# A change to a kernel

A Trainium2 kernel in raw Bass. Each change is traced through the code before it is run; then its result is given, and at the end why.

## The inputs

From the reference program:

~~~python
kernel_name = 'mk_seq_preln_d1_jaxref_r8_37098c'
_drawn_inputs = setup_inputs
def setup_inputs(seed: int=0):
    np.random.seed(seed)
    _w = jnp.asarray
    def _L0_attn_setup():
        import jax, jax.numpy as jnp
        import numpy as np
        D_MODEL = 128
        N_HEADS = 16
        WINDOW = 32
        SEQ = 512
        BATCH = 1
        NEG_INF = -1e+30
        key = jax.random.key(seed)
        ks = jax.random.split(key, 5)
        scale = 0.02
        inp = {'x': jax.random.normal(ks[0], (BATCH, SEQ, D_MODEL), jnp.float32)}
        for i, name in enumerate(['Wq', 'Wk', 'Wv', 'Wo']):
            inp[name] = jax.random.normal(ks[1 + i], (D_MODEL, D_MODEL), jnp.float32) * scale
        for name in ['bq', 'bk', 'bv', 'bo']:
            inp[name] = jnp.zeros((D_MODEL,), jnp.float32)
        return inp
    _L0_attn_in = _L0_attn_setup()
    def _L0_ffn_setup():
        import jax, jax.numpy as jnp
        import numpy as np
        LORA_DIM = 16
        LORA_TOKEN_INDEX = 1
        B, S, D, H = (4, 256, 128, 512)
        key = jax.random.key(seed)
        ks = jax.random.split(key, 6)
        x = jax.random.normal(ks[0], (B, S, D), dtype=jnp.float32)
        W1 = jax.random.normal(ks[1], (H, D), dtype=jnp.float32) * 0.02
        b1 = jnp.zeros((H,), dtype=jnp.float32)
        W2 = jax.random.normal(ks[2], (D, H), dtype=jnp.float32) * 0.02
        b2 = jnp.zeros((D,), dtype=jnp.float32)
        scale = jnp.asarray(0.001, dtype=jnp.float32)
        return {'x': x, 'W1': W1, 'b1': b1, 'W2': W2, 'b2': b2, 'scale': scale}
    _L0_ffn_in = _L0_ffn_setup()
    _d = {'L0_attn_x': _L0_attn_in['x'], 'L0_attn_Wq': _L0_attn_in['Wq'], 'L0_attn_bq': _L0_attn_in['bq'], 'L0_attn_Wk': _L0_attn_in['Wk'], 'L0_attn_bk': _L0_attn_in['bk'], 'L0_attn_Wv': _L0_attn_in['Wv'], 'L0_attn_bv': _L0_attn_in['bv'], 'L0_attn_Wo': _L0_attn_in['Wo'], 'L0_attn_bo': _L0_attn_in['bo'], 'L0_ffn_W1': _L0_ffn_in['W1'], 'L0_ffn_b1': _L0_ffn_in['b1'], 'L0_ffn_W2': _L0_ffn_in['W2'], 'L0_ffn_b2': _L0_ffn_in['b2'], 'L0_ffn_scale': _L0_ffn_in['scale']}
    _x0 = _d['L0_attn_x']
    _d['L0_attn_x'] = jax.random.normal(jax.random.fold_in(jax.random.key(seed), 1), (1, 2048, 128), dtype=_x0.dtype)
    del _x0
    return _d
def setup_inputs(seed=0):
    import zlib
    import numpy as np
    out = dict(_drawn_inputs(seed))
    spreads = {'L0_attn_bq': (0.0, 0.8),
     'L0_attn_bk': (0.0, 0.8),
     'L0_attn_bv': (0.0, 0.383),
     'L0_attn_bo': (0.0, 0.1),
     'L0_ffn_b1': (0.0, 0.323),
     'L0_ffn_b2': (0.0, 0.1)}
    factors = {'L0_attn_Wq': 8.0, 'L0_attn_Wk': 8.0, 'L0_attn_Wv': 6.297}
    for name, (base, spread) in spreads.items():
        noise = np.random.default_rng([zlib.crc32(name.encode()), seed]).standard_normal(out[name].shape)
        drawn = base * np.exp(spread * noise) if base else spread * noise
        out[name] = jnp.asarray(drawn.astype(out[name].dtype))
    for name, factor in factors.items():
        out[name] = (out[name] * factor).astype(out[name].dtype)
    return out
~~~

## The kernel

This version passes the check below. Parts that the changes do not touch are left out, as marked.

~~~python
from contextlib import ExitStack
import concourse.bass as bass
from concourse import mybir
from concourse.alu_op_type import AluOpType as ALU
ACT = mybir.ActivationFunctionType
F32 = mybir.dt.float32
BF16 = mybir.dt.bfloat16
U32 = mybir.dt.uint32
AX = mybir.AxisListType
P = 128
D = 128
HEADS, HD = 16, 8
GH = 4
NG = HEADS // GH
WIN = 32
CHUNK = 256
BLOCKS = CHUNK // WIN
TILES = CHUNK // P
UNITS = 4
UB = BLOCKS // UNITS
KW = CHUNK + WIN
VC = GH * HD + GH
SLOTS = 8
# ... lines 24 to 26 left out
HID = 512
HC = HID // P
LORA_AT = 1
FT = 4
FC = FT * P
def block_kernel(nc, x, Wq, bq, Wk, bk, Wv, bv, Wo, bo, W1, b1, W2, b2, scale, out):
    S = x.shape[1]
    NT = S // P
    NCH = S // CHUNK
    SUPER = NCH // 2
    SU = 2 * UNITS
    NU = SUPER * SU
    NF = S // FC
    x_t = x.rearrange("a (t p) d -> p (a t) d", p=P)
    out_t = out.rearrange("a (t p) d -> p (a t) d", p=P)
    with ExitStack() as ctx:
        def sb(name, shape, dt=F32):
            return ctx.enter_context(nc.sbuf_tensor(name, shape, dt))
        def two(name, shape, dt=F32):
            return [sb(f"{name}{i}", shape, dt) for i in range(2)]
        def bank(name):
            return ctx.enter_context(nc.psum_tensor(name, [P, 512], F32))
        def sem(name):
            return ctx.enter_context(nc.semaphore(name))
        x_sb = sb("x_sb", [P, NT, D])
        x_bo = sb("x_bo", [P, NT, D])
        x1 = sb("x1", [P, NT, D])
        wq, wk, wv, wo = (sb(n, [P, D]) for n in ("wq", "wk", "wv", "wo"))
        w1 = sb("w1", [P, HC, D])
        w2 = sb("w2", [P, HID])
        w1T = sb("w1T", [P, HID])
        w2T = sb("w2T", [P, HC, D])
        scale_c = sb("scale_c", [P, 1])
        bias_rows = sb("bias_rows", [3 + HC, P])
        bias_cols = sb("bias_cols", [P, 3 + HC])
        bqc, bkc, bvc = (bias_cols[:, i:i + 1] for i in range(3))
        b1c = bias_cols[:, 3:]
        bo_row, b2_row = (sb(n, [P, D]) for n in ("bo_row", "b2_row"))
        ident = sb("ident", [P, P])
        ident_bf = sb("ident_bf", [P, P], BF16)
        shift = sb("shift", [P, P])
        pick = sb("pick", [P, 2 * HC])
        ones = sb("ones", [P, P])
        half = sb("half", [P, NT])
        band = sb("band", [2 * WIN, 2, WIN], BF16)
        select = sb("select", [2 * WIN, 2, NG, WIN], BF16)
        one_hot = sb("one_hot", [P, CHUNK], BF16)
        stats1 = sb("stats1", [P, NT, 6])
        mv1 = sb("mv1", [P, NT, 2])
        var1 = sb("var1", [P, NT])
        rstd1 = sb("rstd1", [P, NT])
        xn = two("xn", [P, TILES, D])
        xT = two("xT", [P, CHUNK])
        rest = sb("rest", [P, 2, CHUNK])
        q_parts = two("q_parts", [P, SLOTS, CHUNK], BF16)
        k_parts = two("k_parts", [P, SLOTS, KW], BF16)
        QS = two("QS", [P, 2, NG, GH, CHUNK], BF16)
# ... lines 84 to 97 stand in the diff
        xn2 = two("xn2", [P, FT, D])
        x2T = two("x2T", [P, FC])
        pair1 = sb("pair1", [P, HC, D])
        pair2 = sb("pair2", [P, HC, HC, D // HC])
        hidden = two("hidden", [P, HC, FC])
        y = two("y", [P, FT, D])
        bank_s = [bank("bank_s0"), bank("bank_s1")]
        bank_o = [bank("bank_o0"), bank("bank_o1")]
        bank_t, bank_qk, bank_v, bank_w = (bank(n) for n in ("bank_t", "bank_qk", "bank_v", "bank_w"))
        q_scr, k_scr = (
            [nc.dram_tensor(f"{n}_scr{i}", (2 * NG, GH * HD, SLOTS // 2, width), BF16).ap() for i in range(2)]
            for n, width in (("q", CHUNK), ("k", KW)))
        x_first, x_rest, w_in = sem("x_first"), sem("x_rest"), sem("w_in")
        x_second = sem("x_second")
        w_first, bias_ps, bias_done = sem("w_first"), sem("bias_ps"), sem("bias_done")
        consts, zeroed, zeroed_pool = sem("consts"), sem("zeroed"), sem("zeroed_pool")
        one_hot_set, q_set, slots_ps, slots_set = (
            sem(n) for n in ("one_hot_set", "q_set", "slots_ps", "slots_set"))
# ... lines 116 to 130 stand in the diff
            sem(n) for n in ("even_ps", "pairs_done", "update_ps", "weff_done"))
        h_ps, hidden_done, y_ps, x1b_done, y_done = (
# ... lines 133 to 145 stand in the diff
                body(turn)
            body(SUPER - 1)
        def is_last(turn):
            return isinstance(turn, int) and turn == SUPER - 1
        block = ctx.enter_context(nc.Block())
        @block.sync
        def _(sp):
            sp.dma_start(x_sb[:, 0:TILES], x_t[:, 0:TILES]).then_inc(x_first, 16)
            for dst, src in ((bias_rows[0:1], bq.unsqueeze(0)), (bias_rows[1:2], bk.unsqueeze(0)),
                             (bias_rows[2:3], bv.unsqueeze(0)), (bias_rows[3:], b1.rearrange("(c p) -> c p", p=P)),
                             (wq[:], Wq), (wk[:], Wk), (wv[:], Wv)):
                sp.dma_start(dst, src).then_inc(w_first, 16)
            sp.dma_start(x_sb[:, TILES:2 * TILES], x_t[:, TILES:2 * TILES]).then_inc(x_second, 16)
            sp.dma_start(x_sb[:, 2 * TILES:], x_t[:, 2 * TILES:]).then_inc(x_rest, 16)
            for dst, src in ((w1[:], W1.rearrange("(c p) d -> p c d", p=P)), (w2[:], W2), (wo[:], Wo),
                             (bo_row[:], bo.partition_broadcast(P)), (b2_row[:], b2.partition_broadcast(P)),
                             (scale_c[:], scale.partition_broadcast(P))):
# ... lines 163 to 185 stand in the diff
                for b in range(2):
                    restack(turn, b)
            for f in range(NF):
                sp.wait_ge(y_done, f + 1)
                sp.dma_start(out_t[:, f * FT:(f + 1) * FT], y[f % 2][:]).then_inc(stored[f % 2], 16)
            for b in range(2):
                sp.wait_ge(stored[b], 16 * NF // 2)
        @block.gpsimd
        def _(pool):
# ... lines 195 to 214 stand in the diff
                                        ALU.add).then_inc(x_bo_done, 1)
            nc.gpsimd.memset(ones[:], 1.0).then_inc(zeroed, 1)
            pool.wait_ge(zeroed, 1)
            nc.gpsimd.affine_select(out=ident[:], in_=ones[:], compare_op=ALU.is_equal, fill=0.0, base=0,
                                    pattern=[[-1, P]], channel_multiplier=1).then_inc(consts, 1)
            nc.gpsimd.memset(half[:], -0.5).then_inc(zeroed, 1)
            nc.gpsimd.affine_select(out=ident_bf[:], in_=ones[:], compare_op=ALU.is_equal, fill=0.0, base=0,
                                    pattern=[[-1, P]], channel_multiplier=1).then_inc(consts, 1)
            nc.gpsimd.memset(k_parts[0][:, 0:MASK, 0:WIN], 0.0).then_inc(zeroed, 1)
            nc.gpsimd.memset(k_parts[0][:, MASK:, 0:WIN], NEG).then_inc(zeroed, 1)
# ... lines 225 to 228 left out
            for s in range(2):
                nc.gpsimd.affine_select(out=select[:, s], in_=ones[0:2 * WIN, :].rearrange("p (g r) -> p g r", g=NG),
                                        compare_op=ALU.is_equal, fill=0.0, base=-s, pattern=[[0, NG], [-2, WIN]],
# ... lines 232 to 235 left out
                                        base=0, pattern=[[-1, WIN]], channel_multiplier=1).then_inc(consts, 1)
            pool.wait_ge(consts, 6)
            for kind, fill in ((0, NEG), (1, 0.0)):
                nc.gpsimd.affine_select(out=band[:, kind], in_=band[:, kind], compare_op=ALU.is_gt, fill=fill,
                                        base=WIN, pattern=[[1, WIN]], channel_multiplier=-1).then_inc(consts, 1)
            pool.wait_ge(consts, 8)
# ... lines 242 to 248 stand in the diff
            for b in range(2):
                for hh in range(GH):
                    ge(pool, v_set, GH * b + hh)
# ... lines 252 to 259 stand in the diff
                                    base=-(LORA_AT + 1), pattern=[[-2, 2 * HC]],
                                    channel_multiplier=1).then_inc(consts, 1)
            ln1_rstd(4, 4 * TILES, NT)
# ... lines 263 to 282 stand in the diff
                pe.wait_ge(w_in, 16 * N_W)
                for c in range(HC):
                    nc.tensor.transpose(bank_s[0][:, c * P:(c + 1) * P], w1[:, c], ident[:])
                for c in range(HC):
                    mm = nc.tensor.transpose(bank_s[1][:, c * P:(c + 1) * P], w2[:, c * P:(c + 1) * P], ident[:])
                mm.then_inc(wT_ps, 1)
            def turn_x(c, b):
                pe.wait_ge(xn_done, c + 1)
                ge(pe, xT_done, c)
                for t in range(TILES):
                    mm = nc.tensor.transpose(bank_t[:, t * P:(t + 1) * P], xn[b][:, t], ident[:])
                mm.then_inc(xT_ps, 1)
            def project(c, b):
                pe.wait_ge(xT_done, c + 1)
                ge(pe, rest_done, c)
                nc.tensor.matmul(bank_qk[:, 0:CHUNK], wq[:], xT[b][:], start=True, stop=True)
                nc.tensor.matmul(bank_qk[:, CHUNK:], wk[:], xT[b][:], start=True, stop=True).then_inc(qk_ps, 1)
            def project_v(c, b):
                ge(pe, v_done, c)
                for t in range(TILES):
                    mm = nc.tensor.matmul(bank_v[:, t * D:(t + 1) * D], xT[b][:, t * P:(t + 1) * P], wv[:],
                                          start=True, stop=True)
                mm.then_inc(v_ps, 1)
            def mask_slots():
                pe.wait_ge(consts, 8)
                one_hot_cols = ident_bf[0:2 * WIN, 0:2 * WIN].rearrange("p (e q) -> p q e", e=2).unsqueeze(2)
                band_cols = band[:].unsqueeze(1)
                for s in range(2):
                    pick_rows = select[:, s].rearrange("p g r -> p (g r)")
                    nc.tensor.matmul(bank_o[0][:, s * CHUNK:(s + 1) * CHUNK].rearrange("p (q n e) -> p q n e", q=WIN, e=2),
                                     pick_rows, one_hot_cols.to_broadcast([2 * WIN, WIN, BLOCKS // 2, 2]),
                                     start=True, stop=True)
                    mm = nc.tensor.matmul(bank_o[1][:, s * CHUNK:(s + 1) * CHUNK].rearrange(
                        "p (n e q) -> p n e q", q=WIN, e=2), pick_rows,
                        band_cols.to_broadcast([2 * WIN, BLOCKS // 2, 2, WIN]), start=True, stop=True)
                mm.then_inc(slots_ps, 1)
            def scores(turn, s):
                k, b, u = SU * turn + s, s // UNITS, s % UNITS
                if u == 0:
                    pe.wait_ge(stacked[b], STACKS * turn + STACKS)
                ge(pe, probs_done, k - 1)
                for i in range(UB):
                    j = UB * u + i
                    for g in range(NG):
                        dst = bank_s[s % 2][:, (i * NG + g) * 2 * WIN:(i * NG + g + 1) * 2 * WIN]
                        for o in range(2):
                            mm = nc.tensor.matmul(dst, QS[b][:, o, g].rearrange("p h t -> p (h t)")[:, j::BLOCKS],
                                                  KS[b][:, o, g, j * WIN:(j + 2) * WIN],
                                                  start=(i == 0 and g == 0 and o == 0), stop=False,
                                                  skip_group_check=True)
                mm.then_inc(s_ps, 1)
# ... lines 334 to 343 stand in the diff
                if u == 0:
                    c = 2 * turn + b
                    pe.wait_ge(v_done, c + 1)
                if s % 2 == 0:
                    ge(pe, att_done, (SU // 2) * turn + s // 2 - 1)
                pe.wait_ge(probsT_done, k + 1)
                o = bank_o[(s // 2) % 2]
                for i in range(UB):
                    j = UB * u + i
                    q = j % (P // WIN)
                    for g in range(NG):
                        for w in range(2):
                            mm = nc.tensor.matmul(o[q * WIN:(q + 1) * WIN, g * VC:(g + 1) * VC],
                                                  probsT[s % 2][:, i, g, w, :], V[b][:, j + w, g, :],
                                                  start=(w == 0), stop=(w == 1))
                mm.then_inc(pv_ps, 1)
            def turn_x2(f):
                pe.wait_ge(xn2_done, f + 1)
                ge(pe, x2T_done, f)
                for t in range(FT):
                    mm = nc.tensor.transpose(bank_t[:, t * P:(t + 1) * P], xn2[f % 2][:, t], ident[:])
                mm.then_inc(x2T_ps, 1)
            bank_h = [bank_s[0], bank_s[1], bank_o[0], bank_o[1]]
            bank_y = [bank_qk, bank_v]
            def up(f, c):
                pe.wait_ge(x2T_done, f + 1)
                ge(pe, hidden_done, HC * (f - 1) + c + 1)
                nc.tensor.matmul(bank_h[c][:], w1T[:, c * P:(c + 1) * P], x2T[f % 2][:],
                                 start=True, stop=True).then_inc(h_ps, 1)
            def even_tokens():
                nc.tensor.matmul(bank_qk[:, 0:D], shift[:], xn2[0][:, 0], start=True, stop=True).then_inc(even_ps, 1)
            def weight_update():
                pe.wait_ge(pairs_done, 2 * HC)
# ... lines 377 to 381 left out
            def turn_att(tile, odd):
                pe.wait_ge(att_done, tile + 1)
                ge(pe, x1_done, tile)
                nc.tensor.transpose(bank_w[:, 0:P], att[odd][:], ident[:]).then_inc(attT_ps, 1)
            def out_proj(tile):
                pe.wait_ge(attT_done, tile + 1)
                nc.tensor.matmul(bank_w[:, P:2 * P], attT[:], wo[:], start=True, stop=True).then_inc(wo_ps, 1)
            def step(turn, s, last):
                b, u = s // UNITS, s % UNITS
                first = isinstance(turn, int) and turn == 0
                tiles = SU // 2
# ... lines 393 to 419 left out
                if last and s == 9:
                    pe.wait_ge(weff_done, 2)
                    pe.wait_ge(probs_done, NU)
                    up(0, 0)
                    up(0, 1)
                if last and s == 10:
                    pe.wait_ge(att_done, NT - 1)
                    up(0, 2)
                if last and s == 12:
                    pe.wait_ge(att_done, NT)
# ... lines 430 to 433 left out
            nc.tensor.transpose(bank_v[:, 0:3 + HC], bias_rows[:], ident[0:3 + HC, 0:3 + HC]).then_inc(bias_ps, 1)
# ... lines 435 to 444 left out
            pe.wait_ge(slots_set, 4)
            scores(0, 0)
            turns(pe, body)
            for s in range(SU, SU + 6):
                step(SUPER - 1, s, True)
            def down(f):
                pe.wait_ge(hidden_done, HC * (f + 1))
                ge(pe, y_done, f - 1)
                for t in range(FT):
                    for c in range(HC):
                        mm = nc.tensor.matmul(bank_y[f % 2][:, t * D:(t + 1) * D],
                                              hidden[f % 2][:, c, t * P:(t + 1) * P], w2T[:, c],
                                              start=(c == 0), stop=(c == HC - 1))
                mm.then_inc(y_ps, 1)
            for f in range(1, NF + 1):
                if f < NF:
                    for c in range(HC):
                        up(f, c)
                if f + 1 < NF:
# ... lines 464 to 466 left out
        def _(act):
            def ident_act(dst, src, **kw):
                return nc.scalar.activation(dst, src, ACT.Identity, **kw)
            def copy_xT(c, b):
                act.wait_ge(xT_ps, c + 1)
                ge(act, v_ps, c - 1)
                ident_act(xT[b][:], bank_t[:, 0:CHUNK]).then_inc(xT_done, 1)
            def high(turn, b):
# ... lines 475 to 487 stand in the diff
                if half_ == 0:
                    act.wait_ge(v_ps, c + 1)
                    ge(act, pv_ps, UNITS * (c - 1))
                    if isinstance(turn, int) and turn == 0:
                        act.wait_ge(v_set, GH * (b + 1))
                    if not (isinstance(turn, int) and turn == 0 and b == 0):
                        act.wait_ge(v_done, c)
                        ident_act(V[b][:, 0], V[1 - b][:, BLOCKS])
                blocks = P // WIN
                for q in range(2 * half_, 2 * half_ + 2):
                    for hh in range(GH):
                        dst = V[b][hh * WIN:(hh + 1) * WIN, 1 + q::blocks, :, hh * HD:(hh + 1) * HD]
                        src = bank_v[q * WIN:(q + 1) * WIN, 0:TILES * D].rearrange(
                            "p (t g h d) -> p t g h d", t=TILES, g=NG, h=GH)[:, :, :, hh]
                        cp = ident_act(dst, src)
                if half_ == 1:
                    cp.then_inc(v_done, 1)
            def softmax_exp(turn, s):
                k = SU * turn + s
                act.wait_ge(centred_ps, k + 1)
                ge(act, probsT_done, k - 1)
                nc.scalar.activation(probs[s % 2][:], bank_s[s % 2][:], ACT.Exp,
                                     scale=float(HD) ** -0.5).then_inc(probs_done, 1)
            def copy_attT(tile):
                act.wait_ge(attT_ps, tile + 1)
                ge(act, wo_ps, tile)
                ident_act(attT[:], bank_w[:, 0:P], bias=bvc).then_inc(attT_done, 1)
            def set_slots(b):
                ident_act(q_parts[b][:, MASK:], bank_o[0][:].rearrange("p (s t) -> p s t", s=2)).then_inc(slots_set, 1)
                ident_act(k_parts[b][:, MASK:, WIN:],
                          bank_o[1][:].rearrange("p (s t) -> p s t", s=2)).then_inc(slots_set, 1)
            act.wait_ge(slots_ps, 1)
            set_slots(0)
            copy_xT(0, 0)
            act.wait_ge(bias_ps, 1)
            ident_act(bias_cols[:], bank_v[:, 0:3 + HC]).then_inc(bias_done, 1)
            act.wait_ge(bias_done, 1)
            high(0, 0)
# ... lines 526 to 533 stand in the diff
            ident_act(w1T[:], bank_s[0][:]).then_inc(wT_sb, 1)
            ident_act(w2T[:].rearrange("p c o -> p (c o)"), bank_s[1][:]).then_inc(wT_sb, 1)
            def step(turn, s, last):
                b, u = s // UNITS, s % UNITS
                first = isinstance(turn, int) and turn == 0
                if s % 2 == 0 and not (first and s < 6):
                    copy_attT((SU // 2) * turn + (s - 6) // 2)
                if s < SU:
                    c = 2 * turn + b
                    if not last and u == 1:
                        copy_xT(c + 2, b)
                    if not (first and s == 0):
                        softmax_exp(turn if s >= 1 else turn - 1, (s - 1) % SU)
                    if not last and u == 1:
                        high(turn + 1, b)
                    if not last and u == 2:
                        middle(c + 2, b)
                    if not (last and b == 1) and u >= 2:
                        spread_v(turn if b == 0 else turn + 1, 1 - b, u - 2)
                elif s == SU:
                    softmax_exp(turn, SU - 1)
            def body(turn):
# ... lines 556 to 570 stand in the diff
                dve.wait_ge(consts, 2)
                for s in range(2):
                    cols = one_hot[:].rearrange("p (q s n e) -> p s q n e", s=2, n=BLOCKS // 2, e=2)[:, s]
                    rows = ident_bf[:].rearrange("p (e q c) -> p c q e", e=2, c=SLOTS // 2)[:, 2 + s]
                    nc.vector.tensor_copy(cols, rows.unsqueeze(2).to_broadcast(
                        [P, WIN // 2, BLOCKS // 2, 2])).then_inc(one_hot_set, 1)
            def set_q(b):
                nc.vector.tensor_copy(QS[b][:, 1].rearrange("p g h t -> p (g h) t"),
                                      one_hot[:].unsqueeze(1).to_broadcast([P, NG * GH, CHUNK])).then_inc(q_set, 1)
            def ln1_var(t0, t1):
                for t in range(t0, t1):
                    nc.vector.bn_stats(stats1[:, t], x_sb[:, t]).then_inc(dve_ln, 1)
                dve.wait_ge(dve_ln, t0 + t1)
                for t in range(t0, t1):
                    nc.vector.bn_aggr(mv1[:, t], stats1[:, t]).then_inc(dve_ln, 1)
                dve.wait_ge(dve_ln, 2 * t1)
                nc.vector.tensor_scalar(var1[:, t0:t1], mv1[:, t0:t1, 1], EPS, None, ALU.add).then_inc(var1_done, 1)
            def ln1_norm(c, b):
                ge(dve, xT_ps, c - 1)
                for t in range(TILES):
                    i = TILES * c + t
                    n = nc.vector.tensor_scalar(xn[b][:, t], x_sb[:, i], mv1[:, i, 0:1],
                                                rstd1[:, bass.ds(i, 1)], ALU.subtract, ALU.mult)
# ... lines 594 to 618 stand in the diff
                dve.wait_ge(probs_done, k + 1)
# ... lines 620 to 644 stand in the diff
                    n = nc.vector.tensor_scalar(xn2[f % 2][:, t], x1[:, i], mv2[:, i, 0:1], rstd2[:, i:i + 1],
                                                ALU.subtract, ALU.mult)
                n.then_inc(xn2_done, 1)
            def copy_x2T(f):
                dve.wait_ge(x2T_ps, f + 1)
                ge(dve, h_ps, HC * (f - 1))
                nc.vector.tensor_copy(x2T[f % 2][:], bank_t[:]).then_inc(x2T_done, 1)
            def token_pairs():
                dve.wait_ge(even_ps, 1)
                for t in range(HC):
                    nc.vector.tensor_scalar(pair1[:, t], bank_qk[:, 0:D], pick[:, t:t + 1], None,
                                            ALU.mult).then_inc(pairs_done, 1)
                for t in range(HC):
                    nc.vector.tensor_scalar(pair2[:, :, t], bank_qk[:, 0:D].rearrange("p (i c) -> p c i", c=HC),
                                            pick[:, HC + t:HC + t + 1], None, ALU.mult).then_inc(pairs_done, 1)
            def update_weights():
                dve.wait_ge(update_ps, 1)
                nc.vector.scalar_tensor_tensor(w1T[:], bank_v[:], scale_c[:], w1T[:], ALU.mult,
                                               ALU.add).then_inc(weff_done, 1)
                w2T_flat = w2T[:].rearrange("p c o -> p (c o)")
                nc.vector.scalar_tensor_tensor(w2T_flat, bank_qk[:], scale_c[:], w2T_flat, ALU.mult,
# ... lines 666 to 668 left out
            ln1_var(0, TILES)
            set_one_hot()
            dve.wait_ge(rstd1_done, 1)
            ln1_norm(0, 0)
            dve.wait_ge(x_second, 16)
            ln1_var(TILES, 2 * TILES)
            dve.wait_ge(one_hot_set, 2)
            set_q(0)
            dve.wait_ge(rstd1_done, 2)
# ... lines 678 to 752 stand in the diff
                                        x_bo[:, f * FT:(f + 1) * FT].rearrange("p t d -> p (t d)"),
                                        ALU.add).then_inc(y_done, 1)
                if f == 0:
                    copy_x2T(3)
_INS = ["L0_attn_x", "L0_attn_Wq", "L0_attn_bq", "L0_attn_Wk", "L0_attn_bk", "L0_attn_Wv", "L0_attn_bv",
# ... lines 758 to 776 left out
~~~

## The check

Each version is built for the chip and then run in the instruction-level simulator with its race detector on. The run must end, and the outputs must be finite and agree with the reference within bounds. A version can fail by a data race, a semaphore race, a deadlock, NaN or inf, wrong values, a read of memory that it has not written, or a refusal by the build. The simulator fills memory that was never written with NaN and refuses most reads of bytes that still belong to an earlier tile. The race detector takes semaphore waits and drains, with what follows from them, as order. Queue order serves between TensorE's matmuls and transposes, except in the row-tile case below; on another engine it does not order a compute instruction's write after an earlier compute instruction's read, whatever the distance. It also counts as data races, when nothing orders them, two engines on one PSUM bank and 32-partition quadrant, reads included; two matmuls from different row tiles of one tiling mode into one bank and quadrant; and two Pool instructions in which different Q7 cores both read or both write the same 16 partitions, the cores being counted from each operand's start partition. A wait on an engine's compute instruction covers its earlier compute instructions. Most reads of SBUF or PSUM bytes last written under another tensor's name are refused, padding included.

## Change 1, to the kernel above

~~~diff
--- before.py
+++ after.py
@@ -84,14 +84,13 @@
         KS = two("KS", [P, 2, NG, KW], BF16)
         V = two("V", [P, BLOCKS + 1, NG, VC])
         negmax = two("negmax", [P, UB * NG])
-        negmax_parts = two("negmax_parts", [P, 2, UB * NG], BF16)
+        negmax_low = two("negmax_low", [P, UB * NG], BF16)
         probs = two("probs", [P, UB * NG * 2 * WIN])
         probsT = two("probsT", [P, UB, NG, 2, WIN])
         rden = sb("rden", [P, NG, GH])
         att = two("att", [P, D])
         attT = sb("attT", [P, P])
-        stats2 = sb("stats2", [P, 6])
-        mv2_tile = sb("mv2_tile", [P, 2])
+        stats2 = sb("stats2", [P, NT, 6])
         mv2 = sb("mv2", [P, NT, 2])
         var2 = sb("var2", [P, NT])
         rstd2 = sb("rstd2", [P, NT])
@@ -116,15 +115,17 @@
         wT_ps, wT_sb = sem("wT_ps"), sem("wT_sb")
         dve_ln, var1_done, rstd1_done, xn_done = (sem(n) for n in ("dve_ln", "var1_done", "rstd1_done", "xn_done"))
         xT_ps, xT_done, qk_ps, v_ps = (sem(n) for n in ("xT_ps", "xT_done", "qk_ps", "v_ps"))
-        high_done, rest_done, mid_done, parts_done = (sem(n) for n in ("high_done", "rest_done", "mid_done", "parts_done"))
-        scr_in = [sem("scr_in0"), sem("scr_in1")]
+        x_centred, high_done, rest_done, mid_q_done, mid_done, low_q_done, low_done, repeat_done = (
+            sem(n) for n in ("x_centred", "high_done", "rest_done", "mid_q_done", "mid_done", "low_q_done", "low_done",
+                             "repeat_done"))
+        q_in, k_in = ([sem(f"{n}_in{i}") for i in range(2)] for n in "qk")
         stacked = [sem("stacked0"), sem("stacked1")]
         v_done, v_set, x_bo_done = sem("v_done"), sem("v_set"), sem("x_bo_done")
-        s_ps, max_done, max_high, max_parts, centred_ps, probs_done, probsT_done, pv_ps = (
-            sem(n) for n in ("s_ps", "max_done", "max_high", "max_parts", "centred_ps", "probs_done", "probsT_done",
+        s_ps, max_done, max_parts, centred_ps, probs_done, probsT_done, pv_ps = (
+            sem(n) for n in ("s_ps", "max_done", "max_parts", "centred_ps", "probs_done", "probsT_done",
                              "pv_ps"))
-        rden_done, att_done, attT_ps, attT_done, wo_ps, x1_done, st2_done, ag2_done, mv2_done = (
-            sem(n) for n in ("rden_done", "att_done", "attT_ps", "attT_done", "wo_ps", "x1_done", "st2_done", "ag2_done", "mv2_done"))
+        rden_done, att_done, attT_ps, attT_done, wo_ps, x1_done, st2_done, mv2_done = (
+            sem(n) for n in ("rden_done", "att_done", "attT_ps", "attT_done", "wo_ps", "x1_done", "st2_done", "mv2_done"))
         var2_done, rstd2_done, xn2_done, x2T_ps, x2T_done = (
             sem(n) for n in ("var2_done", "rstd2_done", "xn2_done", "x2T_ps", "x2T_done"))
         even_ps, pairs_done, update_ps, weff_done = (
@@ -133,13 +134,14 @@
             sem(n) for n in ("h_ps", "hidden_done", "y_ps", "x1b_done", "y_done"))
         stored = [sem("stored0"), sem("stored1")]
         N_FIRST, N_W = 7, 6
-        SCR = 2 * 16
         STACKS = (1 + GH) * 16
         def ge(eng, s, value):
             if not isinstance(value, int) or value > 0:
                 eng.wait_ge(s, value)
         def by_query(bank_):
             return bank_[:, 0:CHUNK].rearrange("p (n q) -> p q n", q=WIN)
+        def high_half(t):
+            return t[:].bitcast(BF16)[:, 1::2]
         def turns(eng, body):
             body(0)
             with eng.Fori(1, SUPER - 1) as turn:
@@ -163,23 +165,26 @@
                 sp.dma_start(dst, src).then_inc(w_in, 16)
             def restack(turn, b):
                 c = 2 * turn + b
-                sp.wait_ge(parts_done, c + 1)
                 if isinstance(turn, int) and turn == 0:
                     sp.wait_ge(slots_set, 2 + 2 * b)
-                for scr, slots in ((k_scr[b], k_parts[b]), (q_scr[b], q_parts[b])):
+                sp.wait_ge(repeat_done, c + 1)
+                for low, scr, slots, done in ((low_q_done, q_scr[b], q_parts[b], q_in[b]),
+                                              (low_done, k_scr[b], k_parts[b], k_in[b])):
+                    sp.wait_ge(low, c + 1)
                     sp.dma_start(scr.rearrange("(o g) r c t -> (g r) o (c t)", o=2),
-                                 slots[:].rearrange("p (o c) t -> p o (c t)", o=2)).then_inc(scr_in[b], 16)
+                                 slots[:].rearrange("p (o c) t -> p o (c t)", o=2)).then_inc(done, 16)
                 if isinstance(turn, int) and turn == 0:
                     sp.wait_ge(q_set, 2 + b)
                     if b == 1:
                         sp.wait_ge(zeroed_pool, 1)
                 ge(sp, s_ps, UNITS * (c - 1))
-                sp.wait_ge(scr_in[b], SCR * turn + SCR)
-                sp.dma_start(KS[b][:].rearrange("p o g t -> p (o g) t"),
-                             k_scr[b].rearrange("n r c t -> (r c) n t")).then_inc(stacked[b], 16)
+                sp.wait_ge(q_in[b], 16 * turn + 16)
                 for hh in range(GH):
                     sp.dma_start(QS[b][hh * WIN:(hh + 1) * WIN].rearrange("p o g h t -> p (o g) h t")[:, :, hh, :],
                                  q_scr[b].rearrange("n (h r) c t -> h (r c) n t", h=GH)[hh]).then_inc(stacked[b], 16)
+                sp.wait_ge(k_in[b], 16 * turn + 16)
+                sp.dma_start(KS[b][:].rearrange("p o g t -> p (o g) t"),
+                             k_scr[b].rearrange("n r c t -> (r c) n t")).then_inc(stacked[b], 16)
             for b in range(2):
                 restack(0, b)
             with sp.Fori(1, SUPER) as turn:
@@ -195,20 +200,21 @@
             def ln1_rstd(n, t0, t1):
                 pool.wait_ge(var1_done, n)
                 nc.gpsimd.tensor_tensor(rstd1[:, t0:t1], var1[:, t0:t1], half[:, t0:t1], ALU.pow).then_inc(rstd1_done, 1)
-            def parts(turn, b):
+            def ln1_norm(c, b):
+                tiles = bass.ds(TILES * c, TILES)
+                mean, rstd = (col.to_broadcast([P, TILES, D]) for col in (mv1[:, tiles, 0:1], rstd1[:, tiles].unsqueeze(2)))
+                nc.gpsimd.tensor_tensor(xn[b][:], x_sb[:, tiles], mean, ALU.subtract).then_inc(x_centred, 1)
+                pool.wait_ge(x_centred, c - 1)
+                n = nc.gpsimd.tensor_tensor(xn[b][:], xn[b][:], rstd, ALU.mult)
+                n.then_inc(xn_done, 1)
+            def low_parts(turn, b):
                 c = 2 * turn + b
-                pool.wait_ge(high_done, c + 1)
-                by_one = ones[:, 0:1].unsqueeze(2).to_broadcast([P, 2, CHUNK])
-                for dst, high in ((q_parts[b][:, 3:5], q_parts[b][:, 2:3]),
-                                  (k_parts[b][:, 3:6:2, WIN:], k_parts[b][:, 1:2, WIN:])):
-                    nc.gpsimd.tensor_tensor(dst, high.to_broadcast([P, 2, CHUNK]), by_one, ALU.mult)
+                pool.wait_ge(mid_q_done, c + 1)
+                nc.gpsimd.tensor_tensor(q_parts[b][:, 5], rest[:, 0], q_parts[b][:, 0],
+                                        ALU.subtract).then_inc(low_q_done, 1)
                 pool.wait_ge(mid_done, c + 1)
-                nc.gpsimd.tensor_tensor(q_parts[b][:, 5], rest[:, 0], q_parts[b][:, 0], ALU.subtract)
-                low = nc.gpsimd.tensor_tensor(k_parts[b][:, 4, WIN:], rest[:, 1], k_parts[b][:, 0, WIN:], ALU.subtract)
-                if isinstance(c, int) and c == 0:
-                    low.then_inc(parts_done, 1)
-                else:
-                    nc.gpsimd.tensor_copy(k_parts[b][:, :, 0:WIN], k_parts[1 - b][:, :, CHUNK:KW]).then_inc(parts_done, 1)
+                nc.gpsimd.tensor_tensor(k_parts[b][:, 4, WIN:], rest[:, 1], k_parts[b][:, 0, WIN:],
+                                        ALU.subtract).then_inc(low_done, 1)
             def add_bo(t0, t1):
                 nc.gpsimd.tensor_tensor(x_bo[:, t0:t1], x_sb[:, t0:t1],
                                         bo_row[:].unsqueeze(1).to_broadcast([P, t1 - t0, D]),
@@ -242,7 +248,7 @@
             ln1_rstd(1, 0, TILES)
             ln1_rstd(2, TILES, 2 * TILES)
             nc.gpsimd.memset(V[0][:], 0.0).then_inc(zeroed, 1)
-            parts(0, 0)
+            low_parts(0, 0)
             nc.gpsimd.memset(QS[1][:, 0].rearrange("p g h t -> p (g h t)").bitcast(U32), 0).then_inc(zeroed_pool, 1)
             nc.gpsimd.memset(V[1][:], 0.0).then_inc(zeroed, 1)
             pool.wait_ge(zeroed, 8)
@@ -252,8 +258,10 @@
                     nc.gpsimd.memset(V[b][hh * WIN:(hh + 1) * WIN, :, :, GH * HD + hh:GH * HD + hh + 1],
                                      1.0).then_inc(v_set, 1)
             pool.wait_ge(v_set, 2 * GH)
-            parts(0, 1)
+            low_parts(0, 1)
             ln1_rstd(3, 2 * TILES, 4 * TILES)
+            pool.wait_ge(rstd1_done, 3)
+            ln1_norm(2, 0)
             nc.gpsimd.affine_select(out=shift[:], in_=ones[:], compare_op=ALU.is_equal, fill=0.0, base=1,
                                     pattern=[[-1, P]], channel_multiplier=1).then_inc(consts, 1)
             nc.gpsimd.affine_select(out=pick[:], in_=ones[:, 0:2 * HC], compare_op=ALU.is_equal, fill=0.0,
@@ -263,20 +271,33 @@
             pool.wait_ge(w_in, 16 * N_W)
             pool.wait_ge(x_rest, 16)
             add_bo(0, 2 * TILES)
+            low_parts(1, 0)
+            ln1_norm(3, 1)
             add_bo(2 * TILES, 4 * TILES)
-            for b in range(2):
-                parts(1, b)
+            low_parts(1, 1)
             add_bo(4 * TILES, NT)
+            pool.wait_ge(rstd1_done, 4)
             with pool.Fori(2, SUPER) as turn:
                 for b in range(2):
-                    parts(turn, b)
-            for half_ in range(2):
-                i0, i1 = half_ * NT // 2, (half_ + 1) * NT // 2
-                pool.wait_ge(var2_done, half_ + 1)
+                    ln1_norm(2 * turn + b, b)
+                    low_parts(turn, b)
+            def ln2_rstd(f):
+                i0, i1 = f * FT, (f + 1) * FT
+                pool.wait_ge(var2_done, f + 1)
                 nc.gpsimd.tensor_tensor(rstd2[:, i0:i1], var2[:, i0:i1], half[:, i0:i1], ALU.pow).then_inc(rstd2_done, 1)
+            def add_b2(f):
+                i0, i1 = f * FT, (f + 1) * FT
                 nc.gpsimd.tensor_tensor(x_bo[:, i0:i1], x1[:, i0:i1],
-                                        b2_row[:].unsqueeze(1).to_broadcast([P, NT // 2, D]),
+                                        b2_row[:].unsqueeze(1).to_broadcast([P, FT, D]),
                                         ALU.add).then_inc(x1b_done, 1)
+            ln2_rstd(0)
+            ln2_rstd(1)
+            add_b2(0)
+            add_b2(1)
+            ln2_rstd(2)
+            add_b2(2)
+            ln2_rstd(3)
+            add_b2(3)
         @block.tensor
         def _(pe):
             def turn_weights():
@@ -334,10 +355,10 @@
             def centre(turn, s):
                 k = SU * turn + s
                 pe.wait_ge(max_parts, k + 1)
-                for part in range(2):
+                for part, last in ((high_half(negmax[s % 2]), False), (negmax_low[s % 2][:], True)):
                     mm = nc.tensor.matmul(bank_s[s % 2][:].rearrange("p (a k) -> p a k", k=2 * WIN), ident_bf[:],
-                                          negmax_parts[s % 2][:, part].unsqueeze(2).to_broadcast([P, UB * NG, 2 * WIN]),
-                                          start=False, stop=(part == 1), skip_group_check=True)
+                                          part.unsqueeze(2).to_broadcast([P, UB * NG, 2 * WIN]),
+                                          start=False, stop=last, skip_group_check=True)
                 mm.then_inc(centred_ps, 1)
             def values(turn, s):
                 k, b, u = SU * turn + s, s // UNITS, s % UNITS
@@ -475,13 +496,14 @@
                 c = 2 * turn + b
                 act.wait_ge(qk_ps, c + 1)
                 if not (isinstance(turn, int) and turn == 0):
-                    act.wait_ge(scr_in[b], SCR * turn)
-                ge(act, parts_done, c)
+                    act.wait_ge(q_in[b], 16 * turn)
+                    act.wait_ge(k_in[b], 16 * turn)
+                ge(act, repeat_done, c)
                 ident_act(q_parts[b][:, 2].rearrange("p (q n) -> p q n", q=WIN), by_query(bank_qk), bias=bqc)
                 ident_act(k_parts[b][:, 1, WIN:], bank_qk[:, CHUNK:], bias=bkc).then_inc(high_done, 1)
             def middle(c, b):
                 act.wait_ge(rest_done, c + 1)
-                ident_act(q_parts[b][:, 0:2], rest[:, 0:1].to_broadcast([P, 2, CHUNK]))
+                ident_act(q_parts[b][:, 0:2], rest[:, 0:1].to_broadcast([P, 2, CHUNK])).then_inc(mid_q_done, 1)
                 ident_act(k_parts[b][:, 0:3:2, WIN:], rest[:, 1:2].to_broadcast([P, 2, CHUNK])).then_inc(mid_done, 1)
             def spread_v(turn, b, half_):
                 c = 2 * turn + b
@@ -526,8 +548,8 @@
             copy_xT(1, 1)
             middle(0, 0)
             high(0, 1)
+            set_slots(1)
             middle(1, 1)
-            set_slots(1)
             spread_v(0, 0, 0)
             spread_v(0, 0, 1)
             act.wait_ge(wT_ps, 1)
@@ -556,15 +578,20 @@
                 for s in range(SU):
                     step(turn, s, is_last(turn))
             turns(act, body)
+            bank_h = [bank_s[0], bank_s[1], bank_o[0], bank_o[1]]
+            def gelu(f, c):
+                act.wait_ge(h_ps, HC * f + c + 1)
+                nc.scalar.activation(hidden[f % 2][:, c], bank_h[c][:], ACT.Gelu,
+                                     bias=b1c[:, c:c + 1]).then_inc(hidden_done, 1)
             for s in range(SU, SU + 5):
                 step(SUPER - 1, s, True)
-            bank_h = [bank_s[0], bank_s[1], bank_o[0], bank_o[1]]
-            for f in range(NF):
+                if s >= SU + 2:
+                    gelu(0, s - SU - 2)
+            gelu(0, HC - 1)
+            for f in range(1, NF):
                 ge(act, y_ps, f - 1)
                 for c in range(HC):
-                    act.wait_ge(h_ps, HC * f + c + 1)
-                    nc.scalar.activation(hidden[f % 2][:, c], bank_h[c][:], ACT.Gelu,
-                                         bias=b1c[:, c:c + 1]).then_inc(hidden_done, 1)
+                    gelu(f, c)
         @block.vector
         def _(dve):
             def set_one_hot():
@@ -594,25 +621,28 @@
                 n.then_inc(xn_done, 1)
             def split_rest(c, b):
                 dve.wait_ge(high_done, c + 1)
-                ge(dve, parts_done, c)
+                ge(dve, low_done, c)
                 nc.vector.scalar_tensor_tensor(rest[:, 0].rearrange("p (q n) -> p q n", q=WIN), by_query(bank_qk), bqc,
                                                q_parts[b][:, 2].rearrange("p (q n) -> p q n", q=WIN),
                                                ALU.add, ALU.subtract)
                 nc.vector.scalar_tensor_tensor(rest[:, 1], bank_qk[:, CHUNK:], bkc, k_parts[b][:, 1, WIN:],
                                                ALU.add, ALU.subtract).then_inc(rest_done, 1)
+            def repeat_high(c, b):
+                nc.vector.tensor_copy(q_parts[b][:, 3:5], q_parts[b][:, 2:3].to_broadcast([P, 2, CHUNK]))
+                rep = nc.vector.tensor_copy(k_parts[b][:, 3:6:2, WIN:],
+                                            k_parts[b][:, 1:2, WIN:].to_broadcast([P, 2, CHUNK]))
+                if not (isinstance(c, int) and c == 0):
+                    rep = nc.vector.tensor_copy(k_parts[b][:, :, 0:WIN], k_parts[1 - b][:, :, CHUNK:KW])
+                rep.then_inc(repeat_done, 1)
             def row_max(turn, s):
                 k = SU * turn + s
                 dve.wait_ge(s_ps, k + 1)
-                ge(dve, max_parts, k - 1)
+                ge(dve, centred_ps, k - 1)
                 nc.vector.tensor_reduce(negmax[s % 2][:], bank_s[s % 2][:].rearrange("p (a k) -> p a k", k=2 * WIN),
                                         AX.X, ALU.max, negate=True).then_inc(max_done, 1)
             def split_max(turn, s):
-                k = SU * turn + s
-                dve.wait_ge(max_done, k + 1)
-                ge(dve, centred_ps, k - 1)
-                nc.vector.tensor_copy(negmax_parts[s % 2][:, 0], negmax[s % 2][:]).then_inc(max_high, 1)
-                dve.wait_ge(max_high, k + 1)
-                nc.vector.tensor_tensor(negmax_parts[s % 2][:, 1], negmax[s % 2][:], negmax_parts[s % 2][:, 0],
+                dve.wait_ge(max_done, SU * turn + s + 1)
+                nc.vector.tensor_tensor(negmax_low[s % 2][:], negmax[s % 2][:], high_half(negmax[s % 2]),
                                         ALU.subtract).then_inc(max_parts, 1)
             def turn_probs(turn, s):
                 k = SU * turn + s
@@ -620,25 +650,32 @@
                 ge(dve, pv_ps, k - 1)
                 nc.vector.transpose(probsT[s % 2][:].rearrange("p i g w q -> p (i g w q)"),
                                     probs[s % 2][:]).then_inc(probsT_done, 1)
+            def heads_out(odd):
+                return bank_o[odd][:, 0:NG * VC].rearrange("p (g c) -> p g c", g=NG)
+            def denominators(tile, odd):
+                dve.wait_ge(pv_ps, 2 * tile + 2)
+                ge(dve, att_done, tile)
+                nc.vector.reciprocal(rden[:], heads_out(odd)[:, :, GH * HD:]).then_inc(rden_done, 1)
             def normalise(tile, odd):
-                o = bank_o[odd][:, 0:NG * VC].rearrange("p (g c) -> p g c", g=NG)
-                dve.wait_ge(pv_ps, 2 * tile + 2)
-                nc.vector.reciprocal(rden[:], o[:, :, GH * HD:]).then_inc(rden_done, 1)
                 dve.wait_ge(rden_done, tile + 1)
                 ge(dve, attT_ps, tile - 1)
                 nc.vector.tensor_tensor(att[odd][:].rearrange("p (g h d) -> p g h d", g=NG, h=GH),
-                                        o[:, :, 0:GH * HD].rearrange("p g (h d) -> p g h d", h=GH),
+                                        heads_out(odd)[:, :, 0:GH * HD].rearrange("p g (h d) -> p g h d", h=GH),
                                         rden[:].unsqueeze(3).to_broadcast([P, NG, GH, HD]),
                                         ALU.mult).then_inc(att_done, 1)
             def residual(tile):
                 dve.wait_ge(wo_ps, tile + 1)
                 dve.wait_ge(x_bo_done, 3)
                 nc.vector.tensor_tensor(x1[:, tile], bank_w[:, P:2 * P], x_bo[:, tile], ALU.add).then_inc(x1_done, 1)
-            def var2_plus(half_):
-                i0, i1 = half_ * NT // 2, (half_ + 1) * NT // 2
+            def ln2_var(f):
+                i0, i1 = f * FT, (f + 1) * FT
+                dve.wait_ge(st2_done, i1)
+                for i in range(i0, i1):
+                    nc.vector.bn_aggr(mv2[:, i], stats2[:, i]).then_inc(mv2_done, 1)
                 dve.wait_ge(mv2_done, i1)
                 nc.vector.tensor_scalar(var2[:, i0:i1], mv2[:, i0:i1, 1], EPS, None, ALU.add).then_inc(var2_done, 1)
             def ln2_norm(f):
+                dve.wait_ge(rstd2_done, f + 1)
                 ge(dve, x2T_ps, f - 1)
                 for t in range(FT):
                     i = FT * f + t
@@ -678,75 +715,67 @@
             ln1_norm(1, 1)
             dve.wait_ge(bias_done, 1)
             split_rest(0, 0)
+            repeat_high(0, 0)
             dve.wait_ge(x_rest, 16)
             ln1_var(2 * TILES, 4 * TILES)
             set_q(1)
+            dve.wait_ge(slots_set, 4)
             split_rest(1, 1)
+            repeat_high(1, 1)
             ln1_var(4 * TILES, NT)
-            dve.wait_ge(rstd1_done, 3)
             def step(turn, s, last):
                 b, u = s // UNITS, s % UNITS
                 first = isinstance(turn, int) and turn == 0
                 tiles = SU // 2
-                if s == 0 and not first and not last:
-                    dve.wait_ge(rstd1_done, 4)
-                if s < SU and not last and u == 0:
-                    ln1_norm(2 * turn + b + 2, b)
                 tile = tiles * turn + s // 2 - 4
                 rows = s % 2 == 0 and not first
+                out_tile = tiles * turn + (s - 5) // 2
+                outs = s % 2 == 1 and not (first and s < 5) and s < SU + 4
                 if rows:
                     dve.wait_ge(x1_done, tile + 1)
                 if s < SU:
                     row_max(turn, s)
                 if rows:
-                    nc.vector.bn_stats(stats2[:], x1[:, tile]).then_inc(st2_done, 1)
+                    nc.vector.bn_stats(stats2[:, tile] if isinstance(tile, int) else stats2[:, bass.ds(tile, 1)],
+                                       x1[:, tile]).then_inc(st2_done, 1)
+                if outs:
+                    denominators(out_tile, (s - 5) // 2 % 2)
                 if s < SU:
                     split_max(turn, s)
-                if rows:
-                    dve.wait_ge(st2_done, tile + 1)
                 if not (first and s < 2) and s < SU + 2:
                     turn_probs(turn if s >= 2 else turn - 1, (s - 2) % SU)
-                if rows:
-                    nc.vector.bn_aggr(mv2_tile[:], stats2[:]).then_inc(ag2_done, 1)
-                    dve.wait_ge(ag2_done, tile + 1)
-                    nc.vector.tensor_scalar(mv2[:, tile], mv2_tile[:], 1.0, None, ALU.mult).then_inc(mv2_done, 1)
-                if s % 2 == 1 and not (first and s < 5) and s < SU + 4:
-                    normalise(tiles * turn + (s - 5) // 2, (s - 5) // 2 % 2)
+                if outs:
+                    normalise(out_tile, (s - 5) // 2 % 2)
                 if s % 2 == 1 and not (first and s < 7):
                     residual(tiles * turn + (s - 7) // 2)
-                if last and s == 0:
-                    var2_plus(0)
-                if last and s == 2:
-                    dve.wait_ge(rstd2_done, 1)
-                    ln2_norm(0)
-                if last and s == 4:
-                    ln2_norm(1)
-                if last and s == 6:
-                    copy_x2T(0)
-                if last and s == 8:
-                    copy_x2T(1)
+                if last and s in (0, 1):
+                    ln2_var(s)
+                if last and s in (2, 4):
+                    ln2_norm(s // 2 - 1)
+                if last and s in (6, 8):
+                    copy_x2T(s // 2 - 3)
                 if last and s == 5:
                     token_pairs()
                 if last and s == 7:
                     update_weights()
-                if s < SU:
-                    c = 2 * turn + b
-                    if not last and u == 1:
-                        split_rest(c + 2, b)
+                    ln2_var(2)
+                if last and s == 10:
+                    ln2_norm(2)
+                if s < SU and not last and u == 1:
+                    split_rest(2 * turn + b + 2, b)
+                    repeat_high(2 * turn + b + 2, b)
             def body(turn):
                 for s in range(SU):
                     step(turn, s, is_last(turn))
             turns(dve, body)
             for s in range(SU, SU + 7):
                 step(SUPER - 1, s, True)
-            var2_plus(1)
-            dve.wait_ge(rstd2_done, 2)
-            ln2_norm(2)
+            ln2_var(3)
             ln2_norm(3)
             copy_x2T(2)
             bank_y = [bank_qk, bank_v]
-            dve.wait_ge(x1b_done, 2)
             for f in range(NF):
+                dve.wait_ge(x1b_done, f + 1)
                 dve.wait_ge(y_ps, f + 1)
                 ge(dve, stored[f % 2], 16 * (f // 2))
                 nc.vector.tensor_tensor(y[f % 2][:].rearrange("p t d -> p (t d)"), bank_y[f % 2][:],
~~~

### Trace

1. Hunks in order.
 - Buffers: `negmax_parts` becomes `negmax_low` (bf16 [P,8]); `stats2` becomes [P,NT,6]; `mv2_tile` goes.
 - Semaphores: `parts_done`, `scr_in`, `max_high`, `ag2_done` go; `x_centred`, `mid_q_done`, `low_q_done`, `low_done`, `repeat_done`, `q_in`, `k_in` come.
 - `high_half`: odd bf16 halves of an fp32 tile.
 - SP `restack`: q and k stored separately, q stacked first.
 - Pool: `ln1_norm` for chunks 2 to 7, `low_parts`, per-four-tile `ln2_rstd` and `add_b2`.
 - PE `centre`: high half read out of `negmax`.
 - ACT: new waits in `high`, `mid_q_done`, `set_slots(1)` earlier, `gelu(0,0)` to `gelu(0,2)` inside the drain steps.
 - DVE: `repeat_high`, reordered waits in `row_max`/`split_max`, `denominators` split from `normalise`, `ln2_var` per four tiles.
 Sizes: NT=16, 8 chunks, SUPER=4, SU=8, NU=32, NF=4, UB*NG=8. SBUF grows by a few hundred bytes.

2. `xn_done` now has two incrementers: DVE for c=0,1, Pool for c=2..7. Can Pool's third increment meet an earlier wait? `ln1_norm(2, 0)` follows `low_parts(0, 1)`, which waits `mid_q_done` >= 2. That comes from `middle(1,1)`, after `rest_done` 2, `high_done` 2, `qk_ps` 2, and so after PE's `turn_x(1)` and its wait `xn_done` >= 2. The increments are in one order. The chain also puts the reads of xn[0] and xn[1] before Pool's overwrites. For c=4, `low_parts(1,0)` gives the same proof.

3. Inputs of Pool `ln1_norm`: for c=2, tiles 4 and 5. `ln1_rstd(3, ...)` waits `var1_done` 3, which covers DVE's `mv1[:,4:8]` and, through DVE's `x_rest` wait, `x_sb`. `pool.wait_ge(rstd1_done, 3)` covers rstd1 up to tile 8; c=4..7 have the wait for 4 before the loop. The in-place multiply reads the subtraction's output: `x_centred` is 1 after c=2, wait c-1=1; at c=7 the count is 6, wait 6. Broadcasts are [P,2,1] to [P,2,128], all SBUF fp32, all starting at partition 0, so each Q7 core keeps its own partitions.

4. Can Pool's order block `turn_x(3)`? `ln1_norm(3,1)` follows `low_parts(1,0)`, which needs ACT `middle(2,0)` at s=2 and DVE `split_rest(2,0)` at s=1; both precede chunk 3's work in the second half of turn 0. The third `add_bo` follows `low_parts(1,1)`, needing ACT s=6 and DVE s=5; DVE's first `residual` waiting `x_bo_done` 3 is at s=7. ACT's `copy_attT(0)` at s=6 needs `normalise(0)` at DVE s=5. No cycle.

5. `repeat_high(c)` copies all eight slots of `k_parts[1 - b][:, :, CHUNK:KW]`. Who wrote them? Slot 1: ACT `high(c-1)`. Slots 0 and 2: ACT `middle(c-1)`. Slot 4: Pool. `split_rest` waits `low_done` >= c, and Pool waited `mid_done` c before that. Mask slots: `dve.wait_ge(slots_set, 4)` stands before the first such copy. Slots 3 and 5 are DVE's own previous write, and the Trainium skill says the DVE pipeline drain does not make a same-engine read-after-write safe. Is there a wait? ACT `high(c)` has `ge(act, repeat_done, c)` and then gives `high_done` c+1, on which DVE waits: DVE to ACT to DVE. For c=1 ACT waits `repeat_done` 1. Ordered.

6. Overwrites of the parts. `high(c)` refills buffer b: the DMAs of c-2 are behind `q_in[b]`, `k_in[b]` >= 16*turn, and DVE's halo read in `repeat_high(c-1)` is behind `repeat_done` >= c. DVE, ACT and Pool writes for c all follow `high_done`. The concurrent writes touch disjoint bytes: columns 0:32 against 32:288, slots 3,5 against 0,2 and 4. `rest` is refilled only after `low_done` >= c, which includes ACT's reads through `mid_done`.

7. SP: the q DMA needs q slots 0,1 (`mid_q_done`, behind `low_q_done`), 2, 3 and 4 (`repeat_done`), 5 (`low_q_done`), mask (`slots_set`). The k DMA adds `low_done`; Pool's earlier memset of the k halo is covered by waiting on a later Pool instruction. Each scratch read waits for its own full 16: `q_in` 16*turn+16 before QS, `k_in` before KS. The five stack DMAs still make STACKS=80, so PE's wait holds.

8. Start-up cycle? ACT: `high(0,0)`, `copy_xT(1,1)`, `middle(0,0)`, `high(0,1)` waiting `repeat_done` 1, `set_slots(1)`, `middle(1,1)`. DVE: `split_rest(0,0)`, `repeat_high(0,0)` (gives 1), `ln1_var`, `set_q(1)`, wait `slots_set` 4, `split_rest(1,1)`. `slots_set` 4 comes before ACT's wait for `rest_done` 2. With `set_slots(1)` after `middle(1,1)` this would close a cycle; the moved line opens it. Pool `low_parts(0,0)` needs only `middle(0,0)`. No cycle.

9. `negmax`: bitcast gives [P,16] bf16, `1::2` the 8 high halves, a truncation; an odd bf16 start is element aligned, which the Trainium skill allows. The low part is the rounded remainder, and any leftover is common to a whole softmax row. PE now reads `negmax` itself, so `row_max(k)` must wait for `centre(k-2)`: `ge(dve, centred_ps, k - 1)` does. That also covers `negmax_low` and DVE's own read in `split_max(k-2)`, since PE waited on `max_parts`. `scores(k)` already waits `probs_done` k-1, which implies `centre(k-2)`, so no new blocking.

10. `denominators` now waits before `split_max(k)`. At odd s it needs `pv_ps` 2*tile+2 = k-3, that is `values(k-4)`. Its probsT came at DVE step k-2, so DVE has supplied it. Could PE place `values(k-4)` after `centre(k)`? The body of PE `step` is left out. Printed evidence: ACT's `spread_v` at s=2 waits `pv_ps` 8*turn, hence `values` of three steps earlier, before ACT can run exp(2) in step 3, which `scores(4)` needs. This fits values three steps behind, so `values(k-4)` lies in step k-1, ahead of `centre(k)`. A small residual doubt stays over the unseen order.
 rden is reused only after `att_done` >= tile, and read after `rden_done` tile+1.

11. Statistics: rows run from turn 1 s=0 (tile 0) to drain s=14 (tile 15). In turn 3, `ln2_var(0)` at s=0 finds 9 `st2_done`, needs 4; `ln2_var(1)` needs 8; at s=7 `ln2_var(2)` finds 12; the last finds 16. `mv2_done` grows by 4 a call to i1. The dynamic output `stats2[:, bass.ds(tile, 1)]` is [P,1,6] in the rolled loop; the Trainium skill does not say how the builder treats that shape for bn_stats, and only the register case uses it.

12. `ln2_norm(2)` at s=10 overwrites xn2[0]: `x2T_ps` >= 1 covers the transpose, `token_pairs` at s=5 waited `even_ps`, and `update_weights` at s=7 waited `update_ps`. `rstd2_done` 3 needs `var2_done` 3 from s=7. `add_b2(f)` rewrites x_bo tiles after `var2_done` f+1, hence after their residual reads; the output add waits `x1b_done` f+1.

13. `gelu(0,0)` at ACT s=10 needs `up(0,0)`, PE s=9, after `probs_done` 32 (ACT s=8). `gelu(0,1)` likewise. `gelu(0,2)` at s=12 comes after `copy_attT(15)`; PE's `up(0,2)` needs `att_done` 15, DVE s=9. `gelu(0,3)` needs PE s=12. PE's `up(0, c)` matmuls wait on no hidden count. `copy_attT(14)` precedes `gelu(0,0)`, so out_proj is not held in a ring.

14. No fault is met. The riskiest new access is DVE's halo copy of its own slots 3 and 5, closed by `ge(act, repeat_done, c)` followed by `high_done`. Remaining doubts are the unseen PE step order and the dynamic bn_stats output. The forecast is a pass.

Verdict before the run: it passes the check (chance of passing: 77 in 100).

### Result

The version passed the check.

## Why change 1 passed

A near version failed with a data race:

~~~text
RaceCondition: Single-core race (core 0)
READ(xn0) without proper synchronization with prior op WRITE(xn0) which is Pool instruction #38, but this READ is only synchronized with Pool instructions through #37.
Prior Instruction I-217 :  PL TensorTensor wait:S[rstd1_done]>=3 out=[dt.float32@xn0_set:[[256, 128], [1, 256]]] in=[dt.float32@x_sb_set+512:[[2048, 128], [1, 256]], dt.float32@mv1_set+8:[[32, 128], [2, 2], [0, 128]]] op=AluOpType.subtract 
Current Instruction I-218 :  PL TensorTensor out=[dt.float32@xn0_set:[[256, 128], [1, 256]]] in=[dt.float32@xn0_set:[[256, 128], [1, 256]], dt.float32@rstd1_set+4:[[16, 128], [1, 2], [0, 128]]] op=AluOpType.mult  update:S[xn_done]++1
~~~

From that version to this one:

~~~diff
--- before.py
+++ after.py
@@ -116,6 +116,6 @@
         dve_ln, var1_done, rstd1_done, xn_done = (sem(n) for n in ("dve_ln", "var1_done", "rstd1_done", "xn_done"))
         xT_ps, xT_done, qk_ps, v_ps = (sem(n) for n in ("xT_ps", "xT_done", "qk_ps", "v_ps"))
-        high_done, rest_done, mid_q_done, mid_done, low_q_done, low_done, repeat_done = (
-            sem(n) for n in ("high_done", "rest_done", "mid_q_done", "mid_done", "low_q_done", "low_done",
+        x_centred, high_done, rest_done, mid_q_done, mid_done, low_q_done, low_done, repeat_done = (
+            sem(n) for n in ("x_centred", "high_done", "rest_done", "mid_q_done", "mid_done", "low_q_done", "low_done",
                              "repeat_done"))
         q_in, k_in = ([sem(f"{n}_in{i}") for i in range(2)] for n in "qk")
@@ -204,5 +204,6 @@
                 tiles = bass.ds(TILES * c, TILES)
                 mean, rstd = (col.to_broadcast([P, TILES, D]) for col in (mv1[:, tiles, 0:1], rstd1[:, tiles].unsqueeze(2)))
-                nc.gpsimd.tensor_tensor(xn[b][:], x_sb[:, tiles], mean, ALU.subtract)
+                nc.gpsimd.tensor_tensor(xn[b][:], x_sb[:, tiles], mean, ALU.subtract).then_inc(x_centred, 1)
+                pool.wait_ge(x_centred, c - 1)
                 n = nc.gpsimd.tensor_tensor(xn[b][:], xn[b][:], rstd, ALU.mult)
                 n.then_inc(xn_done, 1)
~~~

The place most easily broken is Pool's new `ln1_norm`. It centres `xn[b]` with one `tensor_tensor` and then multiplies the same buffer in place, so the second Pool instruction reads what the one before it wrote.

The near version had no wait between the two. Its message names exactly that pair: I-217, the subtract writing xn0, is Pool instruction #38, and I-218, the multiply, reads xn0 while synchronized only through #37. The lines that differ are `.then_inc(x_centred, 1)` on the subtract and `pool.wait_ge(x_centred, c - 1)` before the multiply.

The rule comes from the check's text and the message: only semaphore waits and drains count as order here, and Pool's program order is not enough for a read after a write.

The count is exact. `ln1_norm` starts at c=2, where one increment has been made and the wait is for 1. At c=7 six have been made and the wait is for 6. Pool alone increments `x_centred`, so no other increment can meet the wait.

On the chip the GPSIMD page describes stale reads where a different core wrote the partitions. Both operands here start at partition 0, so each core reads back its own partitions. Whether the unguarded pair would harm a chip is not run.

The trace in hindsight. The forecast was right. Step 3 decided it: it set the `x_centred` counts 1 against 1 at c=2 and 6 against 6 at c=7, and both recount correctly. It did not say that the pair would fail without the wait, and step 14 named another access, the halo copy of slots 3 and 5, as the riskiest; the near version's failure lies in step 3's pair. Step 10 rested on PE's `step`, which is partly left out, and inferred the place of `values` from ACT's `spread_v` wait. Step 11 left open the `bass.ds(tile, 1)` output of `bn_stats`. The pass settles both for the build and the simulator, not for a chip.

To carry over. When a change adds an in-place pair of Pool instructions on one buffer, check for a wait that covers the first one, or an explicit drain, before the second, and recount a wait at the first and last trip.
